# Four stacked self-attention layers with batch and group normalisation

A Trainium2 kernel in raw Bass, and a series of changes to it. Each change is traced through the code, then its result is given.

Layers 0 and 1 run in `one_head`, a raw program in which each engine has its own instruction stream and semaphores are the ordering between engines. Each fp32 operand is split into a high and a low part (`XH`/`XL`, `WH`/`WL`), and the Tensor engine sums three products per unit into one of two `psD` slots that it fills in the order of a list of units. Scalar makes the high parts, except those of the weights, and the exponentials. Vector makes low parts, row maxima and residuals, and in layer 1 `normalise` writes the normalised batch to `X` and its group-normalised form to `XN`. GpSimd scales the probabilities (`norm`), adds the layer 0 bias to `X` (`shift`) and computes `XL` for the later batches of layer 1, while layers 2 and 3 run afterwards in `eight_heads`.

## The inputs

The reference program's inputs, by name, type and shape:

~~~text
x: float32 [4, 256, 32, 32]
L0_conv_Wq: float32 [32, 256]
L0_conv_bq: float32 [32]
L0_conv_Wk: float32 [32, 256]
L0_conv_bk: float32 [32]
L0_conv_Wv: float32 [256, 256]
L0_conv_bv: float32 [256]
L0_conv_gamma: float32 []
L0_conv_bn_w: float32 [256]
L0_conv_bn_b: float32 [256]
L1_conv_gamma: float32 [256]
L1_conv_beta: float32 [256]
L1_conv_qkv_w: float32 [768, 256]
L1_conv_qkv_b: float32 [768]
L1_conv_proj_w: float32 [256, 256]
L1_conv_proj_b: float32 [256]
L2_conv_gn_w: float32 [256]
L2_conv_gn_b: float32 [256]
L2_conv_qkv_w: float32 [768, 256]
L2_conv_qkv_b: float32 [768]
L2_conv_proj_w: float32 [256, 256]
L2_conv_proj_b: float32 [256]
L3_conv_norm_scale: float32 [256]
L3_conv_norm_bias: float32 [256]
L3_conv_qkv_w: float32 [768, 256]
L3_conv_qkv_b: float32 [768]
L3_conv_proj_w: float32 [256, 256]
L3_conv_proj_b: float32 [256]
~~~

## The kernel

This version passes the check below. Parts that the changes do not touch are left out, as marked.

~~~python
from contextlib import ExitStack
import concourse.bass as bass
from concourse import mybir
ALU = mybir.AluOpType
ACT = mybir.ActivationFunctionType
AX = mybir.AxisListType
F32 = mybir.dt.float32
F32R = mybir.dt.float32r
BF16 = mybir.dt.bfloat16
B, C, N = 4, 256, 1024
PART = 128
CT = C // PART
NT = N // PART
HALF = N // 2
HEADS, CH = 8, 32
QUADH = 4
GROUPS = HEADS // QUADH
K0 = C // 8
STACK = 3 * CH
EPS = 1e-5
STEPS = 2 * NT * QUADH
DIRECT = 2
ADDS = NT - DIRECT - 1
STACK_DMAS = 6
PC = {"gamma0": 0, "bnw": 1, "bnb": 3, "bqk0": 5}
# ... lines 26 to 29 left out
NPAR = PC["bv0"] + 2
def attention_stack(nc, x, w0, w1, w2, w3, wp1, wp2, wp3, par_d, ident_d, gmat_d, out):
    with ExitStack() as ctx:
        def sb(name, shape, dt=F32, scope=ctx):
            return scope.enter_context(nc.sbuf_tensor(name, shape, dt))
        def sem(name):
            return ctx.enter_context(nc.semaphore(name))
        X = sb("X", [PART, B, CT, N])
        PAR = sb("PAR", [PART, NPAR])
# ... lines 39 to 41 left out
        VAR = sb("VAR", [PART, CT])
        RSTD = sb("RSTD", [PART, CT])
        MH = sb("MH", [PART, B * CT])
        MV = sb("MV", [PART, CT, 2])
        TMP = sb("TMP", [PART, CT])
        BNS = sb("BNS", [PART, CT, B * 2, 6])
        psD = ctx.enter_context(nc.psum_tensor("psD", [PART, 2, N], F32))
        psA = ctx.enter_context(nc.psum_tensor("psA", [PART, 2, HALF], F32))
        psO = ctx.enter_context(nc.psum_tensor("psO", [PART, 2, HALF], F32))
        def par(name, n=1, p=PART):
            return PAR[0:p, PC[name]:PC[name] + n]
# ... lines 53 to 58 left out
        wp_loaded = [None] + [sem(f"wp_loaded_{layer}") for layer in (1, 2, 3)]
        def split_products(e, out_ap, terms):
            last = None
            for i, (w, m) in enumerate(terms):
                last = e.matmul(out_ap, w, m, start=(i == 0), stop=(i == len(terms) - 1))
            return last
        def wait(e, s, value):
            if not isinstance(value, int) or value > 0:
                e.wait_ge(s, value)
        def single_heads():
            with ExitStack() as stage:
                XH = sb("XH", [PART, CT, N], F32R, stage)
                XL = sb("XL", [PART, CT, N], F32R, stage)
                XN = sb("XN", [PART, CT * N], F32, stage)
                KH = sb("KH", [PART, 2, N], F32R, stage)
                KL = sb("KL", [PART, 2, N], F32R, stage)
                QH = sb("QH", [PART, 2, N], F32R, stage)
                QL = sb("QL", [PART, 2, N], F32R, stage)
                VH = sb("VH", [PART, NT, C], F32R, stage)
                VL = sb("VL", [PART, NT, C], F32R, stage)
                PR = sb("P", [PART, 2, N], F32, stage)
                PTH = sb("PTH", [PART, 2, NT, HALF], F32R, stage)
                PTL = sb("PTL", [PART, 2, NT, HALF], F32R, stage)
                AH = sb("AH", [PART, CT, HALF], F32R, stage)
                AL = sb("AL", [PART, CT, HALF], F32R, stage)
                WH = sb("WH", [PART, CT, 3 * C], F32R, stage)
                WL = sb("WL", [PART, CT, 3 * C], F32R, stage)
                WPH = sb("WPH", [PART, CT, C], F32R, stage)
                WPL = sb("WPL", [PART, CT, C], F32R, stage)
                NM = sb("NM", [PART, 4], F32, stage)
                SS = sb("SS", [PART, 4], F32, stage)
                RS = sb("RS", [PART, 4], F32, stage)
                GBV = sb("GBV", [PART, CT], F32, stage)
                BNF = sb("BNF", [PART, CT, 2], F32, stage)
                MB = sb("MB", [PART, CT, B, 2], F32, stage)
                GSB = sb("GSB", [PART, CT, B, 2], F32, stage)
                VRB = sb("VRB", [PART, CT, B], F32, stage)
                RGB = sb("RGB", [PART, CT, B], F32, stage)
                SCB = sb("SCB", [PART, CT, B, 2], F32, stage)
# ... lines 98 to 107 left out
                def one_head(layer):
# ... lines 109 to 111 left out
                    NQK = 4 if L1 else 1
                    n = f"_{layer}"
                    unit_full = sem("unit_full" + n)
                    unit_low, exp_done = sem("unit_low_taken" + n), sem("exp_done" + n)
                    unit_high, max_done = sem("unit_high_taken" + n), sem("max_done" + n)
                    sum_inv, normed = sem("sum_inverted" + n), sem("probabilities_normed" + n)
                    t_full, t_high, t_low = sem("transposed" + n), sem("transposed_high" + n), sem("transposed_low" + n)
                    av_full, a_high, av_free = sem("av_full" + n), sem("a_high" + n), sem("av_free" + n)
                    xn_done, xh_done, xl_done = sem("xn_done" + n), sem("xh_done" + n), sem("xl_done" + n)
                    bn_done = sem("batch_normed" + n)
                    stacked, shifted = sem("stacked" + n), sem("x_shifted" + n)
                    order = [("k", i, 0) for i in range(NQK)] + [("s", 0, 0), ("s", 1, 0)]
                    for b in range(B):
                        for i in range(NT):
                            if i < 6:
                                order.append(("s", i + 2, b))
# ... lines 128 to 147 left out
                    def k_terms(i):
                        return (KH, KL, QH, QL)[i // 2 * 2][:, i % 2, :], (KH, KL, QH, QL)[i // 2 * 2 + 1][:, i % 2, :]
                    with nc.Block() as block:
                        @block.tensor
                        def _(e):
                            def slot_taken(u):
                                k = index[u]
                                if k >= 2:
                                    old = order[k - 2]
                                    if old[0] == "s":
                                        e.wait_ge(exp_done, exps[old])
                                    else:
                                        e.wait_ge(unit_low, lows[old])
                                return k % 2
                            def project(i, b):
                                if i == 0:
                                    if b == 0:
                                        e.wait_ge(w_low[layer], 1)
                                    e.wait_ge(xh_done, CT * (b + 1))
                                slot = slot_taken(("k", i, b))
                                width = PART if L1 else 2 * K0
                                cols = slice(PART * i, PART * i + width)
                                for k, (ww, xx) in enumerate(((WH, XH), (WL, XH), (WH, XL))):
                                    if i == 0 and k == 2:
                                        e.wait_ge(xl_done, CT * (b + 1))
                                    for h in range(2):
                                        mv = slice(h * HALF, (h + 1) * HALF)
                                        for t in range(CT):
                                            mm = e.matmul(psD[0:width, slot, mv], ww[:, t, cols], xx[:, t, mv],
                                                          start=(k == t == 0), stop=(k == 2 and t == CT - 1))
                                mm.then_inc(unit_full, 1)
                            def values(i, b):
                                slot = slot_taken(("v", i, b))
                                for j in range(NT // 2):
                                    st = slice((NT // 2 * i + j) * PART, (NT // 2 * i + j + 1) * PART)
                                    mm = split_products(e, psD[:, slot, j * C:(j + 1) * C],
                                                        [(xx[:, t, st], ww[:, t, vcol:vcol + C])
                                                         for xx, ww in ((XH, WH), (XL, WH), (XH, WL)) for t in range(CT)])
                                mm.then_inc(unit_full, 1)
                            def scores(i, b):
                                slot = slot_taken(("s", i, b))
# ... lines 189 to 194 left out
                                for h in range(2):
# ... lines 196 to 201 left out
                                    mm = split_products(e, psD[:, slot, mv], terms)
                                mm.then_inc(unit_full, 1)
                            def transposes(i, b):
                                g = NT * b + i
                                e.wait_ge(normed, g + 1)
                                wait(e, t_low, g)
                                for s in range(NT):
                                    mm = e.transpose(psT[:, s * PART:(s + 1) * PART],
                                                     PR[:, i % 2, s * PART:(s + 1) * PART], ident[:, :])
                                mm.then_inc(t_full, 1)
                            def weigh(b, h, part):
                                t, first = part // 2, part % 2 * (NT // 2)
# ... lines 214 to 224 left out
                                if first:
                                    mm.then_inc(av_full, 1)
                            def project_out(h, b):
                                slot = slot_taken(("p", h, b))
# ... lines 229 to 231 left out
                                for o in range(CT):
                                    cols = slice(o * PART, (o + 1) * PART)
                                    mm = split_products(e, psD[:, slot, o * HALF:(o + 1) * HALF],
                                                        [(ww[:, t, cols], aa[:, t, :])
                                                         for ww, aa in ((WPH, AH), (WPL, AH), (WPH, AL)) for t in range(CT)])
                                mm.then_inc(unit_full, 1)
                            if L1:
                                e.wait_ge(gn_sums, 1)
# ... lines 240 to 281 left out
                        def _(e):
                            def low(i, b):
                                u = ("k", i, b)
                                e.wait_ge(unit_high, highs[u])
                                p = PART if L1 else 2 * K0
                                hi, lo = k_terms(i) if L1 else (KL[0:p, 0, :], QL[0:p, 0, :])
                                bias = par("bqk1", 4)[:, i:i + 1] if L1 else par("bqk0", 1, p)
                                e.scalar_tensor_tensor(out=lo, in0=psD[0:p, index[u] % 2, :], scalar=bias, in1=hi.bitcast(F32),
                                                       op0=ALU.add, op1=ALU.subtract).then_inc(unit_low, 1)
                            def values_low(i, b):
                                u = ("v", i, b)
                                e.wait_ge(unit_high, highs[u])
                                tiles = slice(i * (NT // 2), (i + 1) * (NT // 2))
                                e.tensor_tensor(VL[:, tiles, :].rearrange("p t c -> p (t c)"), psD[:, index[u] % 2, :],
                                                VH[:, tiles, :].rearrange("p t c -> p (t c)").bitcast(F32),
                                                ALU.subtract).then_inc(unit_low, 1)
                            def row_max(i, b):
                                u = ("s", i, b)
                                e.wait_ge(unit_full, index[u] + 1)
                                g = NT * b + i
                                e.tensor_reduce(NM[:, g % 4:g % 4 + 1], psD[:, index[u] % 2, :], AX.X, ALU.max,
                                                negate=True).then_inc(max_done, 1)
# ... lines 304 to 308 left out
                            def transposed_low(i, b):
# ... lines 310 to 312 left out
                                e.tensor_tensor(PTL[:, i // 4, :, cols], psT.rearrange("p (s t) -> p s t", s=NT),
                                                PTH[:, i // 4, :, cols].bitcast(F32), ALU.subtract).then_inc(t_low, 1)
                            def attended(b, h, c):
                                mv = slice(h * HALF, (h + 1) * HALF)
                                if L1:
                                    e.wait_ge(a_high, CT * (2 * b + h) + c + 1)
                                    e.scalar_tensor_tensor(out=AL[:, c, :], in0=psO[:, c, :], scalar=par("bv1", 2)[:, c:c + 1],
                                                           in1=AH[:, c, :].bitcast(F32), op0=ALU.add,
                                                           op1=ALU.subtract).then_inc(av_free, 1)
                                    return
                                e.wait_ge(av_full, CT * (2 * b + h) + c + 1)
                                e.wait_ge(shifted, CT * (b + 1))
                                e.scalar_tensor_tensor(out=X[:, b, c, mv], in0=psO[:, c, :], scalar=par("gamma0"),
                                                       in1=X[:, b, c, mv], op0=ALU.mult, op1=ALU.add).then_inc(av_free, 1)
                                e.drain()
                                e.bn_stats(BNS[:, c, 2 * b + h, :], X[:, b, c, mv])
# ... lines 329 to 334 left out
                                mv = slice(h * HALF, (h + 1) * HALF)
                                for o in range(CT):
                                    last = e.scalar_tensor_tensor(out=X[:, b, o, mv], in0=psD[:, index[u] % 2, o * HALF:(o + 1) * HALF],
                                                                  scalar=par("bp1", 2)[:, o:o + 1], in1=X[:, b, o, mv],
                                                                  op0=ALU.add, op1=ALU.add)
                                last.then_inc(unit_low, 1)
                            def input_low(b):
                                for t in range(CT):
                                    e.wait_ge(xh_done, CT * b + t + 1)
                                    if L1:
                                        e.wait_ge(xn_done, CT * b + t + 1)
                                    src = XN[:, t * N:(t + 1) * N] if L1 else X[:, b, t, :]
                                    e.tensor_tensor(XL[:, t, :], src, XH[:, t, :].bitcast(F32), ALU.subtract).then_inc(xl_done, 1)
                            def normalise(b):
                                for t in range(CT):
                                    e.tensor_scalar(X[:, b, t, :], X[:, b, t, :], BNF[:, t, 0:1], BNF[:, t, 1:2],
                                                    ALU.mult, ALU.add).then_inc(bn_done, 1)
                                e.drain()
                                wait(e, xl_done, CT * b)
                                for t in range(CT):
                                    e.tensor_scalar(XN[:, t * N:(t + 1) * N], X[:, b, t, :], SCB[:, t, b, 0:1], SCB[:, t, b, 1:2],
                                                    ALU.mult, ALU.add).then_inc(xn_done, 1)
                            def norm_factors():
                                for t in range(CT):
                                    e.bn_aggr(MV[:, t, :], BNS[:, t].rearrange("p a b -> p (a b)"))
                                e.drain()
                                e.tensor_scalar(VAR[:, :], MV[:, :, 1], EPS, None, ALU.add).then_inc(bn_var, 1)
                                e.wait_ge(bn_rstd, 1)
                                e.tensor_tensor(BNF[:, :, 0], RSTD[:, :], par("bnw", 2), ALU.mult)
# ... lines 364 to 375 left out
                                e.drain()
                                e.tensor_tensor(GSB[:, :, :, 1], GSB[:, :, :, 1], VRB[:, :, :], ALU.add).then_inc(gn_sums, 1)
                                e.wait_ge(gn_full, 1)
                                e.tensor_copy(GSB[:, :, :, :].rearrange("p t b k -> p (t b k)"), psO[:, 0, 0:CT * B * 2])
# ... lines 380 to 383 left out
                                e.drain()
                                e.tensor_scalar(VRB[:, :, :], VRB[:, :, :], EPS, None, ALU.add).then_inc(gn_var, 1)
                                e.wait_ge(gn_rstd, 1)
                                for t in range(CT):
# ... lines 388 to 398 left out
                            else:
                                e.memset(ones[:, :], 1.0).then_inc(s_memset, 1)
                                e.memset(MH[:, :], -0.5).then_inc(s_memset, 1)
                                e.wait_ge(w_loaded[0], 16)
                                e.tensor_copy(WH[:, :, 0:wide], raw(0)).then_inc(w_high[0], 1)
                                e.wait_ge(w_high[0], 1)
                                e.tensor_tensor(WL[:, :, 0:wide], raw(0), WH[:, :, 0:wide].bitcast(F32),
                                                ALU.subtract).then_inc(w_low[0], 1)
                                e.wait_ge(s_const, 48)
                                e.tensor_scalar(GBV[:, :], par("bv0", 2), par("gamma0"), None, ALU.mult).then_inc(s_memset, 1)
                                e.tensor_scalar(par("bqk1", 4)[:, 2:4], par("bqk1", 4)[:, 2:4], C ** -0.5, None,
                                                ALU.mult).then_inc(s_memset, 1)
                            input_low(0)
                            for i in range(NQK):
                                low(i, 0)
                            row_max(0, 0)
                            row_max(1, 0)
                            invert(0, 0)
                            for b in range(B):
                                more = b + 1 < B
                                for i in range(NT):
# ... lines 420 to 431 left out
                                    transposed_low(i, b)
                                    if i == 3:
                                        values_low(0, b)
                                        values_low(1, b)
                                    if L1 and i == 4 and more:
                                        normalise(b + 1)
                                    if not L1 and i == 4 and more:
                                        input_low(b + 1)
                                    if more and i == 5:
                                        for k in range(min(2, NQK)):
                                            low(k, b + 1)
                                    if more and i == 6:
                                        for k in range(2, NQK):
                                            low(k, b + 1)
# ... lines 446 to 453 left out
                                residual(1, B - 1)
                            e.drain()
                        @block.scalar
                        def _(e):
                            def input_high(b):
                                for t in range(CT):
                                    if b and t == 0:
                                        e.wait_ge(unit_full, index["v", 1, b - 1] + 1)
                                    if L1:
                                        e.wait_ge(bn_done, CT * b + t + 1)
                                        e.activation(XH[:, t, :], X[:, b, t, :], ACT.Identity, scale=SCB[:, t, b, 0:1],
                                                     bias=SCB[:, t, b, 1:2]).then_inc(xh_done, 1)
                                    else:
                                        e.wait_ge(x_loaded[b], 16)
                                        e.activation(XH[:, t, :], X[:, b, t, :], ACT.Copy).then_inc(xh_done, 1)
                            def high(i, b):
                                u = ("k", i, b)
                                e.wait_ge(unit_full, index[u] + 1)
                                p = PART if L1 else 2 * K0
                                if not L1:
                                    wait(e, stacked, 16 * STACK_DMAS * b)
                                hi = k_terms(i)[0] if L1 else KL[0:p, 0, :]
                                bias = par("bqk1", 4)[:, i:i + 1] if L1 else par("bqk0", 1, p)
                                e.activation(hi, psD[0:p, index[u] % 2, :], ACT.Identity, bias=bias).then_inc(unit_high, 1)
                            def values_high(i, b):
                                u = ("v", i, b)
                                e.wait_ge(unit_full, index[u] + 1)
                                tiles = slice(i * (NT // 2), (i + 1) * (NT // 2))
                                e.activation(VH[:, tiles, :].rearrange("p t c -> p (t c)"), psD[:, index[u] % 2, :],
                                             ACT.Copy).then_inc(unit_high, 1)
                            def exponent(i, b):
                                g = NT * b + i
# ... lines 486 to 489 left out
                            def transposed_high(i, b):
# ... lines 491 to 493 left out
                                e.activation(PTH[:, i // 4, :, cols], psT.rearrange("p (s t) -> p s t", s=NT),
                                             ACT.Copy).then_inc(t_high, 1)
                            def attended_high(b, h, c):
                                e.wait_ge(av_full, CT * (2 * b + h) + c + 1)
                                if (b or h) and c == 0:
                                    e.wait_ge(unit_full, index["p", 1 - h, b - 1 + h] + 1)
                                e.activation(AH[:, c, :], psO[:, c, :], ACT.Identity,
                                             bias=par("bv1", 2)[:, c:c + 1]).then_inc(a_high, 1)
                            if not L1:
                                e.wait_ge(s_const, 48)
# ... lines 504 to 534 left out
                                attended_high(B - 1, 1, 1)
                        @block.gpsimd
                        def _(e):
                            def input_low(b):
                                for t in range(CT):
                                    e.wait_ge(xh_done, CT * b + t + 1)
                                    e.wait_ge(xn_done, CT * b + t + 1)
                                    e.tensor_tensor(XL[:, t, :], XN[:, t * N:(t + 1) * N], XH[:, t, :].bitcast(F32),
                                                    ALU.subtract).then_inc(xl_done, 1)
                            def shift(b):
                                for t in range(CT):
                                    e.wait_ge(xl_done, CT * b + t + 1)
                                    e.tensor_scalar(X[:, b, t, :], X[:, b, t, :], 1.0, GBV[:, t:t + 1],
                                                    ALU.mult, ALU.add).then_inc(shifted, 1)
                            def norm(i, b):
                                g = NT * b + i
                                e.wait_ge(sum_inv, g + 1)
                                e.tensor_scalar(PR[:, i % 2, :], PR[:, i % 2, :], RS[:, g % 4:g % 4 + 1], 1.0,
                                                ALU.mult, ALU.mult).then_inc(normed, 1)
                            def next_weights(part):
                                if part == 0:
                                    e.wait_ge(w_loaded[1], 16)
                                    e.wait_ge(unit_full, index["v", 1, B - 1] + 1)
                                    e.tensor_scalar(raw(1)[:, :, C:2 * C], raw(1)[:, :, C:2 * C], C ** -0.5, 1.0,
                                                    ALU.mult, ALU.mult).then_inc(w_high[1], 1)
                                    e.wait_ge(w_high[1], 1)
                                    e.tensor_copy(WH[:, :, :], raw(1)).then_inc(w_high[1], 1)
                                elif part == 1:
                                    e.wait_ge(w_high[1], 2)
                                    e.tensor_tensor(WL[:, :, :], raw(1), WH[:, :, :].bitcast(F32), ALU.subtract).then_inc(w_low[1], 1)
                                else:
                                    e.wait_ge(wp_loaded[1], 16)
                                    e.tensor_copy(WPH[:, :, :], raw_wp1).then_inc(wp_high, 1)
                                    e.wait_ge(wp_high, 1)
                                    e.tensor_tensor(WPL[:, :, :], raw_wp1, WPH[:, :, :].bitcast(F32), ALU.subtract).then_inc(wp_low, 1)
                            if L1:
                                e.wait_ge(bn_var, 1)
                                e.tensor_tensor(RSTD[:, :], VAR[:, :], MH[:, 0:CT], ALU.pow).then_inc(bn_rstd, 1)
                                e.wait_ge(gn_var, 1)
                                e.tensor_tensor(RGB[:, :, :].rearrange("p t b -> p (t b)"), VRB[:, :, :].rearrange("p t b -> p (t b)"),
                                                MH[:, :], ALU.pow).then_inc(gn_rstd, 1)
                            if not L1:
                                e.wait_ge(s_memset, 4)
                                shift(0)
                            norm(0, 0)
                            for b in range(B):
                                more = b + 1 < B
                                for i in range(NT):
                                    if i < 7:
                                        norm(i + 1, b)
                                    elif more:
                                        norm(0, b + 1)
                                    if L1 and more and i == 4:
                                        input_low(b + 1)
                                    if not L1 and more and i == 5:
                                        shift(b + 1)
                                    if not L1 and not more and i in (4, 5, 6):
                                        next_weights(i - 4)
                        @block.sync
                        def _(e):
                            if L1:
                                return
                            e.dma_start(raw(0), w_dram[0]).then_inc(w_loaded[0], 16)
                            e.dma_start(X[:, 0], x_v[:, 0]).then_inc(x_loaded[0], 16)
                            for tile, d in ((PAR, par_d), (ident, ident_d), (gmat, gmat_d)):
                                e.dma_start(tile[:, :], d).then_inc(s_const, 16)
                            for b in range(1, B):
                                e.dma_start(X[:, b], x_v[:, b]).then_inc(x_loaded[b], 16)
                            e.wait_ge(w_low[0], 1)
                            e.dma_start(raw(1), w_dram[1]).then_inc(w_loaded[1], 16)
                            e.dma_start(raw_wp1, wp_dram[1]).then_inc(wp_loaded[1], 16)
                            for b in range(B):
                                e.wait_ge(unit_low, lows["k", 0, b])
                                if b >= 2:
                                    e.wait_ge(unit_full, index["s", NT - 1, b - 2] + 1)
                                for dst, src in stack_copies(b % 2):
                                    e.dma_start(dst, src).then_inc(stacked, 16)
                            e.wait_ge(stacked, 16 * STACK_DMAS * B)
                def stack_copies(slot):
                    k, q = slice(0, K0), slice(K0, 2 * K0)
                    for row, part in ((0, KL), (1, QL), (2, KL)):
# ... lines 616 to 620 left out
        ROUNDS = 2 * B
        NGRP = ROUNDS * GROUPS
        M_AT = (5.5, 58)
        HOLES = [[(35, 39)], [(12, 13.5), (35, 39)]]
        XN_AT = 12
        HALVES_AT = {"v": (0, 1), "w": (3.5, 5), "K": (28, 29.3), "Q": (30.6, 31.9), "p": (14.5, 17.5, 20.5, 23.5)}
        BANKS = 4
# ... lines 628 to 645 left out
        def bank(place, k):
            i = (BASE["all"][place] + k) % BANKS
            return psD[:, i // 2, i % 2 * HALF:(i % 2 + 1) * HALF]
        def taken(units, k, engine):
            return sum((u in "vwkqKQ") == (engine == "scalar") for u, _, _ in units[:k])
        UNITS = [side_units(0, True), side_units(1, True), side_units(0, False), side_units(1, False)]
        BASE = {"all": [sum(len(u) for u in UNITS[:i]) for i in range(5)]}
        for _e in ("scalar", "vector"):
            BASE[_e] = [sum(taken(u, len(u), _e) for u in UNITS[:i]) for i in range(5)]
        LOOP = {k: v[4] - v[2] for k, v in BASE.items()}
        TAIL = {k: v[2] + LOOP[k] * (ROUNDS - 1) for k, v in BASE.items()}
        assert LOOP["all"] % BANKS == 0
        assert all("".join(x[0] for x in u[-BANKS:]) == "m" * (BANKS - 1) + "T" for u in UNITS)
        def base_of(kind, place, r):
            return BASE[kind][place] if r is None else r * LOOP[kind] + BASE[kind][place]
# ... lines 661 to 664 left out
        WEIGH = [("av", 0, 13), ("av", 1, 13), ("av", 2, 18), ("av", 3, 18), ("av", 4, 26), ("av", 5, 26),
                 ("av", 6, 30), ("sum", 6, 30), ("av", 7, 34), ("sum", 7, 34), ("pa", NT, 35)]
        LAST_PIECES = [("av", j) for j in range(NT - DIRECT)] + [("sum", j) for j in range(NT - DIRECT, NT - 1)] + [("pa", NT)]
        assert [j for kind, j, _ in WEIGH if kind == "sum"] == list(range(NT - DIRECT, NT))
        HALF_STEPS = STEPS // 2
        TAKE_AT = 35.9
# ... lines 671 to 684 left out
        def eight_heads():
            with ExitStack() as stage:
                eight_heads_in(stage)
        def eight_heads_in(stage):
            XH = sb("XH_8", [PART, CT, N], F32R, stage)
            XL = sb("XL_8", [PART, CT, N], F32R, stage)
            SH = sb("SH", [PART, 2, N], F32, stage)
            SL = sb("SL", [PART, 2, N], F32, stage)
            KS = sb("KS", [PART, 2, QUADH, N], F32R, stage)
            QS = sb("QS", [PART, 2, QUADH, N], F32R, stage)
            V = sb("V", [PART, GROUPS, NT, PART], F32, stage)
            PR = sb("PR", [PART, 4, QUADH * HALF], F32, stage)
            PA = sb("PA", [PART, QUADH * HALF], F32, stage)
            A = sb("A", [PART, CT, N], F32, stage)
            WH = sb("WH_8", [PART, CT, 3 * C], F32R, stage)
            WL = sb("WL_8", [PART, CT, 3 * C], F32R, stage)
            WP = sb("WP", [PART, CT, C], F32, stage)
            VT = sb("VT", [PART, N], F32, stage)
            MX = sb("MX", [PART, 32], F32, stage)
            MROW = sb("MROW", [32, PART], F32R, stage)
            BST = sb("BST", [PART, CT, 2, 6], F32, stage)
            GST = sb("GST", [PART, CT, 2], F32, stage)
            SC = sb("SC", [PART, CT, 2], F32, stage)
            MXH = BNS[:, :, :, :].rearrange("p a b c -> p (a b c)")[:, 0:2 * 32].rearrange("p (h q t) -> p h q t", h=2, q=QUADH)
            raw2 = PR[:, 3, 0:CT * 3 * C].rearrange("p (t n) -> p t n", t=CT)
            w2_high, w2_split = sem("w2_high"), sem("w2_split")
            with nc.Block() as block:
                @block.sync
                def _(e):
                    e.dma_start(raw2, w_dram[2]).then_inc(w_loaded[2], 16)
                    e.dma_start(WP[:, :, :], wp_dram[2]).then_inc(wp_loaded[2], 16)
                @block.vector
                def _(e):
                    e.wait_ge(w_loaded[2], 16)
                    e.tensor_copy(WH[:, :, :], raw2).then_inc(w2_high, 1)
                    e.wait_ge(w2_high, 1)
                    e.tensor_tensor(WL[:, :, :], raw2, WH[:, :, :].bitcast(F32), ALU.subtract).then_inc(w2_split, 1)
                    e.wait_ge(w2_split, 1)
                @block.gpsimd
                def _(e):
                    e.memset(KS[STACK:STACK + 1].bitcast(F32), 1.0)
# ... lines 726 to 733 left out
            def batch(b):
                return X[:, b] if isinstance(b, int) else X[:, bass.ds(b, 1)].rearrange("p b t n -> p (b t) n")
# ... lines 736 to 754 left out
            with nc.Block() as block:
                @block.tensor
                def _(e):
                    def weigh(P, p, h, kind, j):
# ... lines 759 to 774 left out
                        if (kind, j) in LAST_PIECES:
                            mm.then_inc(av_done, 1)
                    def all_taken(place, r, k):
                        engine = "scalar" if k > 0 and UNITS[place][k - 1][0] in "vwkqKQ" else "vector"
# ... lines 779 to 789 left out
                    def unit(place, r, k, G, g, t, layers):
# ... lines 791 to 797 left out
                        elif u in "kqKQ":
                            group, gg = (G, g) if u in "kq" else (G + 1, 1 - g)
                            if u in "kK" and i == 0:
                                wait(e, xh_done, group - gg + CT)
                                wait(e, xl_done, group - gg + CT)
                                if layers[1] == 3:
                                    e.wait_ge(w3_split, 1)
# ... lines 805 to 822 left out
                        else:
                            mm = output(full, i, t, layers[3])
                        mm.then_inc(d_full, 1)
                    def phase(P, p, G, g, place, r, layers, proj=None, norm=None, norm_b=None):
                        todo = [] if G is None else [(at, k) for k, (_, at, _) in enumerate(UNITS[place])]
# ... lines 828 to 860 left out
                def _(e):
                    def take_half(P, p, h):
# ... lines 863 to 865 left out
                        e.drain()
                        e.tensor_tensor(out_ap, psO[:, 0, :], out_ap, ALU.mult).then_inc(out_done, 1)
                    def add_residual(i, b, full, layer):
                        c = i // 2
# ... lines 870 to 929 left out
                def _(e):
# ... lines 931 to 964 left out
                    def phase(P, p, G, g, place, r, layers, proj=None, norm=None, norm_b=None):
# ... lines 966 to 982 left out
                        for s in range(STEPS):
                            J = s // QUADH
# ... lines 985 to 1002 left out
                def _(e):
                    def squares(norm):
                        e.wait_ge(mean_done, norm + 1)
                        e.tensor_tensor(TMP[:, :], MV[:, :, 0], MV[:, :, 0], ALU.mult)
                        e.tensor_copy(GST[:, :, 0], MV[:, :, 0])
                        e.drain()
                        e.tensor_tensor(GST[:, :, 1], TMP[:, :], MV[:, :, 1], ALU.add).then_inc(stat_done, 1)
                    def factors(norm, place, r, layer):
                        names = [u for u, _, _ in UNITS[place]]
                        after = len(names) - names[::-1].index("s")
                        e.wait_ge(vec_free, base_of("vector", place, r) + taken(UNITS[place], after, "vector"))
                        e.tensor_tensor(TMP[:, :], MV[:, :, 0], MV[:, :, 0], ALU.mult)
                        e.drain()
                        e.tensor_tensor(TMP[:, :], MV[:, :, 1], TMP[:, :], ALU.subtract)
                        e.drain()
                        e.tensor_scalar(VAR[:, :], TMP[:, :], 1.0, EPS, ALU.mult, ALU.add)
                        e.drain()
                        e.tensor_tensor(RSTD[:, :], VAR[:, :], MH[:, 0:CT], ALU.pow)
                        e.drain()
                        e.tensor_tensor(SC[:, :, 0], RSTD[:, :], par(f"gw{layer}", 2), ALU.mult)
                        e.drain()
                        e.tensor_tensor(TMP[:, :], MV[:, :, 0], SC[:, :, 0], ALU.mult)
                        e.drain()
                        e.tensor_tensor(SC[:, :, 1], par(f"gb{layer}", 2), TMP[:, :], ALU.subtract).then_inc(factors_done, 1)
                    def input_low(norm, norm_b, layer):
                        xb = batch(norm_b)
                        for c in range(CT):
                            e.wait_ge(xh_done, CT * norm + c + 1)
                            e.wait_ge(xn_done, CT * norm + c + 1)
                            e.tensor_tensor(XL[:, c, :], xb[:, c, :] if layer == 2 else SL[:, c, :],
                                            XH[:, c, :].bitcast(F32), ALU.subtract).then_inc(xl_done, 1)
                    def low(group, which):
                        wait(e, high_done, group * 2 + which + 1)
                        e.tensor_tensor(SL[:, which, :].bitcast(F32R), SL[:, which, :], SH[:, which, :],
                                        ALU.subtract).then_inc(low_done, 1)
                    def phase(P, p, G, g, place, r, layers, proj=None, norm=None, norm_b=None):
                        if norm is not None:
                            squares(norm)
                            factors(norm, place, r, layers[2])
                        if P is None:
                            input_low(norm, norm_b, layers[2])
                            for which in range(4):
                                low(which // 2, which % 2)
                            return
                        for h in range(2):
                            for j in range(1, ADDS + 1):
                                J = h * NT + j
                                wait(e, exp_done, STEPS * P + QUADH * (J + 1))
                                if j == 1:
                                    wait(e, av_done, NT * (2 * P + h))
                                else:
                                    wait(e, sum_done, ADDS * (2 * P + h) + j - 1)
                                e.tensor_tensor(PA[:, :], PR[:, (J - 1) % 4, :] if j == 1 else PA[:, :],
                                                PR[:, J % 4, :], ALU.add).then_inc(sum_done, 1)
                                if norm is not None and h == 0 and j == 3:
                                    input_low(norm, norm_b, layers[2])
                            if G is not None and h == 0:
                                for which in range(2):
                                    low(G + 1, which)
                    all_phases(e, phase)
                @block.sync
                def _(e):
                    for G in range(NGRP):
                        g = G % 2
                        e.wait_ge(low_done, 2 * (G + 1))
                        wait(e, st_full, STEPS * (G - 1))
                        for q in range(QUADH):
                            rows = slice(CH * q, CH * (q + 1))
                            for r in range(3):
                                dst = slice(CH * r, CH * (r + 1))
                                e.dma_start(KS[dst, g, q, :].bitcast(F32),
                                            (SH, SL, SH)[r][rows, 0, :]).then_inc(stack_dma[q], 16)
                                e.dma_start(QS[dst, g, q, :].bitcast(F32),
                                            (SH, SH, SL)[r][rows, 1, :]).then_inc(stack_dma[q], 16)
                        if G == NGRP // 2 - 1:
                            stacks_filled(e, G)
                            e.dma_start(w3_staged, w_dram[3]).then_inc(w3_loaded, 16)
                        if G == NGRP // 2 + 1:
                            e.wait_ge(d_full, units_full(G, "p"))
                            e.dma_start(WP[:, :, :], wp_dram[3]).then_inc(wp_loaded[3], 16)
                        b = G // 2 - 2 - B
                        if g == 0 and b >= 0:
                            e.dma_start(out_v[:, b], X[:, b]).then_inc(s_out, 16)
                        e.wait_ge(vec_free, units_taken(G, "T"))
                        e.dma_start(QS[STACK:STACK + 1, g, :, :].rearrange("p q n -> p (q n)").bitcast(F32),
                                    MROW[:, :].bitcast(F32)).then_inc(row_dma, 16)
                    e.dma_start(out_v[:, B - 2], X[:, B - 2]).then_inc(s_out, 16)
                    e.wait_ge(vec_free, TAIL["vector"] + 2 * CT)
                    e.dma_start(out_v[:, B - 1], X[:, B - 1]).then_inc(s_out, 16)
                    e.wait_ge(s_out, 16 * B)
# ... lines 1093 to 1135 left out
def kernel(**inputs):
# ... lines 1137 to 1140 left out
    args = [nc.dram_tensor(k, a.shape, mybir.dt.from_np(a.dtype), kind="ExternalInput").ap() for k, a in arrays.items()]
    args.append(nc.dram_tensor("out", (B, C, N), F32, kind="ExternalOutput").ap())
# ... lines 1143 to 1146 left out
~~~

## The check

Each version is built for the chip and then run in the instruction-level simulator with its race detector on. The run must end, and the outputs must be finite and agree with the reference within bounds. A version can fail by a data race (a PSUM bank conflict among them), a semaphore race, a deadlock, NaN or inf, wrong values, a read of memory that it has not written, or a refusal by the build. The simulator fills memory that was never written with NaN and refuses most reads of bytes that still belong to an earlier tile.

## Change 1, to the kernel above

~~~diff
--- before.py
+++ after.py
@@ -457,15 +457,15 @@
                         def _(e):
                             def input_high(b):
                                 for t in range(CT):
+                                    if L1:
+                                        e.wait_ge(xn_done, CT * b + t + 1)
+                                        src = XN[:, t * N:(t + 1) * N]
+                                    else:
+                                        e.wait_ge(x_loaded[b], 16)
+                                        src = X[:, b, t, :]
                                     if b and t == 0:
                                         e.wait_ge(unit_full, index["v", 1, b - 1] + 1)
-                                    if L1:
-                                        e.wait_ge(bn_done, CT * b + t + 1)
-                                        e.activation(XH[:, t, :], X[:, b, t, :], ACT.Identity, scale=SCB[:, t, b, 0:1],
-                                                     bias=SCB[:, t, b, 1:2]).then_inc(xh_done, 1)
-                                    else:
-                                        e.wait_ge(x_loaded[b], 16)
-                                        e.activation(XH[:, t, :], X[:, b, t, :], ACT.Copy).then_inc(xh_done, 1)
+                                    e.activation(XH[:, t, :], src, ACT.Copy).then_inc(xh_done, 1)
                             def high(i, b):
                                 u = ("k", i, b)
                                 e.wait_ge(unit_full, index[u] + 1)
@@ -538,9 +538,8 @@
                             def input_low(b):
                                 for t in range(CT):
                                     e.wait_ge(xh_done, CT * b + t + 1)
-                                    e.wait_ge(xn_done, CT * b + t + 1)
-                                    e.tensor_tensor(XL[:, t, :], XN[:, t * N:(t + 1) * N], XH[:, t, :].bitcast(F32),
-                                                    ALU.subtract).then_inc(xl_done, 1)
+                                    src = XN[:, t * N:(t + 1) * N] if L1 else X[:, b, t, :]
+                                    e.tensor_tensor(XL[:, t, :], src, XH[:, t, :].bitcast(F32), ALU.subtract).then_inc(xl_done, 1)
                             def shift(b):
                                 for t in range(CT):
                                     e.wait_ge(xl_done, CT * b + t + 1)
~~~

In layer 1 the Scalar engine's `input_high` now copies `XN` after `xn_done` rather than recomputing from `X` after `bn_done`, and GpSimd's `input_low` selects its source by layer and drops its `xn_done` wait. Two things are to be checked: whether `xh_done` implies that the `XN` tile GpSimd reads is complete, and whether `normalise` overwrites `XN` only after both readers have finished.

Vector writes `XN` in the second loop of `normalise(b)` with one `xn_done` increment per tile, so tile t of batch b brings the count to 2b + t + 1. Scalar waits for that count before the `ACT.Copy` that reads the tile, and the copy raises `xh_done` on completion. GpSimd waits for `xh_done` at 2b + t + 1, so write, copy and subtraction form one chain and the dropped wait is implied by it.

Ahead of the `XN` writes for batch b stands `wait(e, xl_done, CT * b)`. Batch b cannot feed that count, because its `xh_done` needs an `xn_done` issued behind the wait. The value 2b therefore means that every subtraction of batches 0 to b-1 has finished, and each of those had awaited Scalar's copy of its tile, so both readers are done.

Scalar's new `xn_done` wait closes no circle: `bn_done` came from the same `normalise(b)`, and between its two loops Vector only drains and waits for `xl_done`. `project(0, b - 1)` already needed `xl_done` at 2b before its unit became full, and `low(0, b - 1)`, queued on Vector ahead of `normalise(b)`, took that unit.

Verdict: it passes the check.

Result: the version passed the check.

## Change 2, on top of change 1

~~~diff
--- before.py
+++ after.py
@@ -348,7 +348,7 @@
                             def normalise(b):
                                 for t in range(CT):
                                     e.tensor_scalar(X[:, b, t, :], X[:, b, t, :], BNF[:, t, 0:1], BNF[:, t, 1:2],
-                                                    ALU.mult, ALU.add).then_inc(bn_done, 1)
+                                                    ALU.mult, ALU.add)
                                 e.drain()
                                 wait(e, xl_done, CT * b)
                                 for t in range(CT):
@@ -408,7 +408,6 @@
                                 e.tensor_scalar(GBV[:, :], par("bv0", 2), par("gamma0"), None, ALU.mult).then_inc(s_memset, 1)
                                 e.tensor_scalar(par("bqk1", 4)[:, 2:4], par("bqk1", 4)[:, 2:4], C ** -0.5, None,
                                                 ALU.mult).then_inc(s_memset, 1)
-                            input_low(0)
                             for i in range(NQK):
                                 low(i, 0)
                             row_max(0, 0)
@@ -435,8 +434,6 @@
                                         values_low(1, b)
                                     if L1 and i == 4 and more:
                                         normalise(b + 1)
-                                    if not L1 and i == 4 and more:
-                                        input_low(b + 1)
                                     if more and i == 5:
                                         for k in range(min(2, NQK)):
                                             low(k, b + 1)
@@ -572,6 +569,7 @@
                                 e.wait_ge(gn_var, 1)
                                 e.tensor_tensor(RGB[:, :, :].rearrange("p t b -> p (t b)"), VRB[:, :, :].rearrange("p t b -> p (t b)"),
                                                 MH[:, :], ALU.pow).then_inc(gn_rstd, 1)
+                            input_low(0)
                             if not L1:
                                 e.wait_ge(s_memset, 4)
                                 shift(0)
@@ -583,7 +581,7 @@
                                         norm(i + 1, b)
                                     elif more:
                                         norm(0, b + 1)
-                                    if L1 and more and i == 4:
+                                    if more and i == 4:
                                         input_low(b + 1)
                                     if not L1 and more and i == 5:
                                         shift(b + 1)
~~~

It moves every `input_low` call from the Vector engine to GpSimd in both layers and drops the `bn_done` increment in `normalise`. Two things are to be checked: whether each `xh_done` value that GpSimd's `input_low` awaits can be reached without a `norm` or `shift` that GpSimd issues later, and whether GpSimd rewrites `XL` only after the Tensor engine's last read of the previous batch.

`shift(b)` starts with `e.wait_ge(xl_done, CT * b + t + 1)`, and that increment comes from a subtraction that awaits `xh_done` of the same tile, so `xh_done` cannot need that `shift`. In the loop GpSimd waits for batch b+1 between `norm(5, b)` and `norm(6, b)`. `transposes(6, b)`, which awaits `norm(6, b)`, also needs `t_low` at 8b + 6, hence `transposed_low(5, b)`. In the version it starts from, layer 0's Vector awaited the same counts in iteration 4, ahead of that call, so they never depended on `norm(6, b)`. In layer 1 the loop slot is unchanged, and `input_low(0)` follows both `ALU.pow` instructions that Vector awaits.

The Tensor engine reads `XL` in `project` and in `values`, and Vector takes a batch's k units before its v units. Scalar raises `xh_done` for batch b only after `unit_full` reaches `index["v", 1, b - 1] + 1`. Matmuls complete in program order (the Trainium skill, "TensorE: Matmul & The Clock Gate"), so every read of batch b-1 has ended before GpSimd's `xh_done` wait passes.

Verdict: it passes the check.

Result: the version passed the check.

## Change 3, to the kernel above

~~~diff
--- before.py
+++ after.py
@@ -164,17 +164,15 @@
                                     if b == 0:
                                         e.wait_ge(w_low[layer], 1)
                                     e.wait_ge(xh_done, CT * (b + 1))
+                                    e.wait_ge(xl_done, CT * (b + 1))
                                 slot = slot_taken(("k", i, b))
                                 width = PART if L1 else 2 * K0
                                 cols = slice(PART * i, PART * i + width)
-                                for k, (ww, xx) in enumerate(((WH, XH), (WL, XH), (WH, XL))):
-                                    if i == 0 and k == 2:
-                                        e.wait_ge(xl_done, CT * (b + 1))
-                                    for h in range(2):
-                                        mv = slice(h * HALF, (h + 1) * HALF)
-                                        for t in range(CT):
-                                            mm = e.matmul(psD[0:width, slot, mv], ww[:, t, cols], xx[:, t, mv],
-                                                          start=(k == t == 0), stop=(k == 2 and t == CT - 1))
+                                for h in range(2):
+                                    mv = slice(h * HALF, (h + 1) * HALF)
+                                    mm = split_products(e, psD[0:width, slot, mv],
+                                                        [(ww[:, t, cols], xx[:, t, mv])
+                                                         for ww, xx in ((WH, XH), (WL, XH), (WH, XL)) for t in range(CT)])
                                 mm.then_inc(unit_full, 1)
                             def values(i, b):
                                 slot = slot_taken(("v", i, b))
~~~

It reorders `project` to finish all products of one half before the other through `split_products`, and moves the `xl_done` wait ahead of `slot_taken`. Two things are to be checked: whether `xl_done` reaches `CT * (b + 1)` without any work the Tensor engine issues after that wait, and whether each half of `psD` is started once, accumulates all its products and is complete when `unit_full` rises.

The old `xl_done` wait stood at `k == 2` of the same unit, behind 2 products × 2 halves × 2 tiles = 8 matmuls. The unit's increment, `mm.then_inc(unit_full, 1)`, follows all of its matmuls, and `slot_taken` only waits. Between the new place and the old one the Tensor engine signals nothing, so nothing that produces `xl_done` can be held back by waiting earlier. For i > 0 the count was already awaited at i = 0, earlier in the same queue.

`HALF` is 512 fp32 values, 2,048 bytes, so each half of a `psD` slot fills one bank. `split_products` receives 3 × `CT` = 6 terms per half and sets `start` at i = 0 and `stop` at i = 5: one start and five accumulations. The Trainium skill's "PSUM — Partial Sum Buffer" says that a starting matmul clears bits only in the bank it writes, so the second half's start leaves the first half alone. It also says that matmuls complete in program order. `mm` is the last matmul of h = 1, so `unit_full` rises after all 12.

Verdict: it passes the check.

Result: the version passed the check.

## Change 4, on top of change 3

~~~diff
--- before.py
+++ after.py
@@ -118,7 +118,6 @@
                     t_full, t_high, t_low = sem("transposed" + n), sem("transposed_high" + n), sem("transposed_low" + n)
                     av_full, a_high, av_free = sem("av_full" + n), sem("a_high" + n), sem("av_free" + n)
                     xn_done, xh_done, xl_done = sem("xn_done" + n), sem("xh_done" + n), sem("xl_done" + n)
-                    bn_done = sem("batch_normed" + n)
                     stacked, shifted = sem("stacked" + n), sem("x_shifted" + n)
                     order = [("k", i, 0) for i in range(NQK)] + [("s", 0, 0), ("s", 1, 0)]
                     for b in range(B):
@@ -336,17 +335,10 @@
                                                                   scalar=par("bp1", 2)[:, o:o + 1], in1=X[:, b, o, mv],
                                                                   op0=ALU.add, op1=ALU.add)
                                 last.then_inc(unit_low, 1)
-                            def input_low(b):
-                                for t in range(CT):
-                                    e.wait_ge(xh_done, CT * b + t + 1)
-                                    if L1:
-                                        e.wait_ge(xn_done, CT * b + t + 1)
-                                    src = XN[:, t * N:(t + 1) * N] if L1 else X[:, b, t, :]
-                                    e.tensor_tensor(XL[:, t, :], src, XH[:, t, :].bitcast(F32), ALU.subtract).then_inc(xl_done, 1)
                             def normalise(b):
                                 for t in range(CT):
                                     e.tensor_scalar(X[:, b, t, :], X[:, b, t, :], BNF[:, t, 0:1], BNF[:, t, 1:2],
-                                                    ALU.mult, ALU.add).then_inc(bn_done, 1)
+                                                    ALU.mult, ALU.add)
                                 e.drain()
                                 wait(e, xl_done, CT * b)
                                 for t in range(CT):
@@ -406,7 +398,6 @@
                                 e.tensor_scalar(GBV[:, :], par("bv0", 2), par("gamma0"), None, ALU.mult).then_inc(s_memset, 1)
                                 e.tensor_scalar(par("bqk1", 4)[:, 2:4], par("bqk1", 4)[:, 2:4], C ** -0.5, None,
                                                 ALU.mult).then_inc(s_memset, 1)
-                            input_low(0)
                             for i in range(NQK):
                                 low(i, 0)
                             row_max(0, 0)
@@ -433,8 +424,6 @@
                                         values_low(1, b)
                                     if L1 and i == 4 and more:
                                         normalise(b + 1)
-                                    if not L1 and i == 4 and more:
-                                        input_low(b + 1)
                                     if more and i == 5:
                                         for k in range(min(2, NQK)):
                                             low(k, b + 1)
@@ -455,15 +444,15 @@
                         def _(e):
                             def input_high(b):
                                 for t in range(CT):
+                                    if L1:
+                                        e.wait_ge(xn_done, CT * b + t + 1)
+                                        src = XN[:, t * N:(t + 1) * N]
+                                    else:
+                                        e.wait_ge(x_loaded[b], 16)
+                                        src = X[:, b, t, :]
                                     if b and t == 0:
                                         e.wait_ge(unit_full, index["v", 1, b - 1] + 1)
-                                    if L1:
-                                        e.wait_ge(bn_done, CT * b + t + 1)
-                                        e.activation(XH[:, t, :], X[:, b, t, :], ACT.Identity, scale=SCB[:, t, b, 0:1],
-                                                     bias=SCB[:, t, b, 1:2]).then_inc(xh_done, 1)
-                                    else:
-                                        e.wait_ge(x_loaded[b], 16)
-                                        e.activation(XH[:, t, :], X[:, b, t, :], ACT.Copy).then_inc(xh_done, 1)
+                                    e.activation(XH[:, t, :], src, ACT.Copy).then_inc(xh_done, 1)
                             def high(i, b):
                                 u = ("k", i, b)
                                 e.wait_ge(unit_full, index[u] + 1)
@@ -536,9 +525,8 @@
                             def input_low(b):
                                 for t in range(CT):
                                     e.wait_ge(xh_done, CT * b + t + 1)
-                                    e.wait_ge(xn_done, CT * b + t + 1)
-                                    e.tensor_tensor(XL[:, t, :], XN[:, t * N:(t + 1) * N], XH[:, t, :].bitcast(F32),
-                                                    ALU.subtract).then_inc(xl_done, 1)
+                                    src = XN[:, t * N:(t + 1) * N] if L1 else X[:, b, t, :]
+                                    e.tensor_tensor(XL[:, t, :], src, XH[:, t, :].bitcast(F32), ALU.subtract).then_inc(xl_done, 1)
                             def shift(b):
                                 for t in range(CT):
                                     e.wait_ge(xl_done, CT * b + t + 1)
@@ -571,6 +559,7 @@
                                 e.wait_ge(gn_var, 1)
                                 e.tensor_tensor(RGB[:, :, :].rearrange("p t b -> p (t b)"), VRB[:, :, :].rearrange("p t b -> p (t b)"),
                                                 MH[:, :], ALU.pow).then_inc(gn_rstd, 1)
+                            input_low(0)
                             if not L1:
                                 e.wait_ge(s_memset, 4)
                                 shift(0)
@@ -582,7 +571,7 @@
                                         norm(i + 1, b)
                                     elif more:
                                         norm(0, b + 1)
-                                    if L1 and more and i == 4:
+                                    if more and i == 4:
                                         input_low(b + 1)
                                     if not L1 and more and i == 5:
                                         shift(b + 1)
~~~

It removes `bn_done`, has `input_high` copy `XN` after `xn_done` in layer 1, and gives all `input_low` work to GpSimd. Two things are to be checked: whether GpSimd's `input_low` can always get its `xh_done` count without a `norm` or `shift` queued behind it, and whether `xh_done` orders GpSimd's reads of `XN` and `X` after the writes of those tiles.

In layer 1 GpSimd runs both `ALU.pow` instructions, raising `bn_rstd` and `gn_rstd` for Vector, before `input_low(0)`. In layer 0 that call precedes `shift(0)`, which itself awaits `xl_done`. In the loop the wait for batch b+1 sits between `norm(5, b)` and `norm(6, b)`. `transposes(6, b)` awaits `norm(6, b)` and also `t_low` at 8b + 6, hence `transposed_low(5, b)`. The version it starts from had Vector await the layer 0 counts in iteration 4, ahead of that call, so they do not need `norm(6, b)`. In layer 1 the slot is the same, and `normalise(b + 1)` needs `xl_done` at 2(b + 1), a count that `project(0, b)` had already awaited before `low(0, b)`, queued ahead on Vector, could take its unit.

Layer 1's `XN` tile gives `xn_done` the value 2b + t + 1, and the load of `X[:, b]` adds 16 to `x_loaded[b]`. Scalar awaits one or the other before the `ACT.Copy` that raises `xh_done`, and GpSimd awaits `xh_done` at 2b + t + 1. Its read therefore follows the write in both layers. `shift` overwrites its `X` tile, and `normalise` its `XN` tiles, only after their `xl_done` waits.

Verdict: it passes the check.

Result: the version passed the check.

## Change 5, to the kernel above

~~~diff
--- before.py
+++ after.py
@@ -341,8 +341,6 @@
                             def input_low(b):
                                 for t in range(CT):
                                     e.wait_ge(xh_done, CT * b + t + 1)
-                                    if L1:
-                                        e.wait_ge(xn_done, CT * b + t + 1)
                                     src = XN[:, t * N:(t + 1) * N] if L1 else X[:, b, t, :]
                                     e.tensor_tensor(XL[:, t, :], src, XH[:, t, :].bitcast(F32), ALU.subtract).then_inc(xl_done, 1)
                             def normalise(b):
~~~

It removes the layer 1 wait on `xn_done` from the Vector engine's `input_low`, leaving the `xh_done` wait ahead of the subtraction that reads `XN`. Two things are to be checked: whether the Vector engine's writes of `XN` in `normalise` are complete before its own `input_low(0)` reads them, and whether the remaining `xh_done` wait implies that the same tile of `XN` has been written.

In `normalise(0)` Vector writes both tiles of `X`, executes `e.drain()`, skips `wait(e, xl_done, 0)` because the value is 0, and then writes the two `XN` tiles. That drain stands ahead of the `XN` writes, and the completion signal that those writes carry is `xn_done`. `input_low(0)` on the same queue now reads `XN` without awaiting it. The Trainium skill's "VectorE: DVE Perf Modes" says that consecutive Vector instructions are not ordered for a read after a write without a semaphore, so queue order does not make the tile complete.

`xh_done` comes from Scalar's `input_high(0)`, which awaits `bn_done` at 1 and computes `XH` from `X` and `SCB`. `bn_done` is raised by the first loop, before any `XN` write, so `xh_done` can stand at 1 while `xn_done` is 0.

The read of tile 0 of `XN` thus races with Vector's write of it. That page also reports that one intervening Vector instruction removed the stale read on a chip, and the tile 1 write is one, but the race detector accepts no such spacing.

Verdict: it fails with a data race.

Result: the version failed with a data race.

~~~text
RaceCondition: Single-core race (core 0)
READ(XN) without proper synchronization with prior op WRITE(XN) which is DVE instruction #186, but this READ is only synchronized with DVE instructions through #185.
Prior Instruction I-3593 : DVE TensorScalarPtr out=[dt.float32@XN_set:[[2048, 128], [1, 1024]]] in=[dt.float32@X_set:[[8192, 128], [1, 1024]], dt.float32@SCB_set:[[16, 128], [1, 1]], dt.float32@SCB_set+1:[[16, 128], [1, 1]]] op0=AluOpType.mult reverse0=False op1=AluOpType.add reverse1=False apply_transpose=False is_tensor_scalar_addr=False is_scalar_tensor_tensor=False is_tensor_tensor_scan=False negate_second_output=False  update:S[xn_done_1]++1
[cut]
~~~
